# A change to a kernel

A Trainium2 kernel in raw Bass. Each change is traced through the code before it is run; then its result is given, and at the end why.

## The inputs

From the reference program:

~~~python
kernel_name = 'mk_conv_attn_hybrid_d2_conv_nchw256_r4_12e807'
~~~

The reference program's inputs, by name, type and shape:

~~~text
x: float32 [4, 64, 16, 16]
L0_conv_w1: float32 [16, 64]
L0_conv_gamma: float32 [16]
L0_conv_beta: float32 [16]
L0_conv_mean: float32 [16]
L0_conv_var: float32 [16]
L0_conv_w2: float32 [196, 16]
L0_conv_b2: float32 [196]
L0_conv_wp: float32 [64, 64]
L1_attn_Wq: float32 [64, 512]
L1_attn_Wk: float32 [64, 512]
L1_attn_Wv: float32 [64, 512]
L1_attn_Wo: float32 [512, 64]
L1_ffn_Wr: float32 [64, 8]
L1_ffn_br: float32 [8]
L1_ffn_W1: float32 [8, 64, 128]
L1_ffn_b1: float32 [8, 128]
L1_ffn_W2: float32 [8, 128, 64]
L1_ffn_b2: float32 [8, 64]
L1_ffn_gamma: float32 [64]
L1_ffn_beta: float32 [64]
~~~

## The kernel

This version passes the check below. Parts that the changes do not touch are left out, as marked.

~~~python
from contextlib import ExitStack
import concourse.bass as bass
from concourse import mybir
F32 = mybir.dt.float32
BF16 = mybir.dt.bfloat16
I32 = mybir.dt.int32
U32 = mybir.dt.uint32
ALU = mybir.AluOpType
ACT = mybir.ActivationFunctionType
AX = mybir.AxisListType
P = 128
B, C, H, W = 4, 64, 16, 16
HW = H * W
BH = B // 2
TOK = P
NS = HW // TOK
NT = BH * NS * 2
NQ = BH * NS
K = 7
PAD = K // 2
GC = 16
G = C // GC
CR = C // 4
QUAD = 32
GPAIR = QUAD // GC
HP = H // 2
WINR = K + 1
TAP0 = 2 * W - 1
TAPS = TAP0 + P + 1
EDGES = [*range(PAD), *range(W - PAD, W)]
PARTS = [(1, 1), (1, 2), (1, 3), (2, 1), (2, 2), (3, 1)]
BIAS0 = CR * len(PARTS)
HEADS = 8
EXP = 8
FF = 128
TOPK = 2
CAPACITY = -(-B * HW * 5 // (4 * EXP))
EPS = 1e-5
BANK = 512
NBANK = 8
C_ID, C_REP, C_PAIR, C_BLK, C_MASK = 0, P, 2 * P, 3 * P, 4 * P
C_GROUP = C_MASK + 4
C_MEAN = C_GROUP + 2 * GPAIR
C_END = C_MEAN + 1
VPARTS, GPART = (slice(0, 2), slice(2, 5)), slice(5, HEADS)
WARM = {"start": 7, "group": 4, "taps": 3, "reduced": 1, "bands": 4, "half": 1, "products": 0, "norm1": 2, "gk": 2, "scores": 3, "softmax": 2, "softmax_end": 0, "z": 2, "m": 3, "output": 2, "norm2": 2, "routing0": 6, "routing1": 6, "second": 0}
CHUNKS = [
    ("gn", "V"), ("w1T", "A"), ("w2T", "A"), ("wrep", "V"), ("y0", "A"), ("bn", "V"), ("y1", "A"),
    ("x0", "A"), ("x1", "A"), ("x2", "A"), ("x3", "A"),
    ("wpT", "A"),
    ("w0", "A"), ("w1", "A"), ("w2", "V"), ("w3", "A"), ("w4", "V"), ("w5", "A"), ("w6", "V"), ("w7", "A"),
    ("t0", "O"), ("t1", "O"), ("t2", "O"), ("t3", "O"), ("d0", "V"), ("d1", "V"), ("d2", "V"), ("d3", "V"),
    ("wvT", "A"), ("b1T", "A"),
    ("gram", "V"), ("eT", "A"), ("gk0", "V"), ("gk1", "A"), ("gks", "V"), ("attn0", "A"), ("attn1", "A"), ("astat", "V"),
    ("o0", "O"), ("o1", "O"), ("o2", "O"), ("z0", "V"), ("z1", "A"), ("z2", "V"), ("z3", "A"), ("m", "V"), ("o3", "O"),
    ("t2T", "A"), ("fT", "A"), ("fsum", "V"), ("logits", "V"),
    ("h0", "A"), ("h1", "A"), ("h2", "A"), ("h3", "A"), ("h4", "A"), ("h5", "A"),
    ("h6", "A"), ("h7", "A"), ("ffn0", "V"), ("ffn1", "V"), ("ffn2", "V"), ("ffn3", "V"), ("nT0", "V"), ("nT1", "V"),
]
INDEX = {name: j for j, (name, _) in enumerate(CHUNKS)}
FIRST = [(t, k, l) for t in range(BH) for k in range(TOPK) for l in range(2)]
E_ACT = [("product", 0), ("product", 1), ("read", 0), ("root", 0), ("product", 2), ("read", 1), ("apply", 0), ("root", 1),
         ("product", 3), ("read", 2), ("apply", 1), ("root", 2), ("read", 3), ("apply", 2), ("root", 3), ("apply", 3)]
E_DVE = [("product", 0), ("product", 1), ("stats", 0), ("moments", 0), ("product", 2), ("invert", 0), ("shift", 0), ("stats", 1),
         ("apply", 0), ("moments", 1), ("product", 3), ("invert", 1), ("shift", 1), ("stats", 2), ("apply", 1), ("moments", 2),
         ("invert", 2), ("shift", 2), ("stats", 3), ("apply", 2), ("moments", 3), ("invert", 3), ("shift", 3), ("apply", 3)]
def reads_until(j):
    return sum(1 for _, r in CHUNKS[:j + 1] if r == CHUNKS[j][1])
def build(nc, d, out):
    with ExitStack() as ctx:
        def sb(name, shape, dt=F32):
            return ctx.enter_context(nc.sbuf_tensor(name, shape, dt))
        def sem(name):
            return ctx.enter_context(nc.semaphore(name))
        consts = sb("consts", [P, C_END])
        ident = consts[:, C_ID:C_ID + P]
        rep = consts[:, C_REP:C_REP + P]
        pair = consts[:, C_PAIR:C_PAIR + P]
        blk = consts[:, C_BLK:C_BLK + P]
# ... lines 80 to 84 left out
        zeros = sb("zeros", [P, BANK], BF16)
        w1 = sb("w1", [CR, C])
        bnv = sb("bnv", [CR, 4])
        bn_ab = sb("bn_ab", [CR + 1, 2])
        bn_t = sb("bn_t", [CR, 4])
        w2l = sb("w2l", [K * K, G, CR + 1])
        w2T = sb("w2T", [CR + 1, G * K * K])
        w2a = sb("w2a", [P, G * K * K], BF16)
        w2r = sb("w2r", [P, G * K * K])
        w2b = sb("w2b", [P, G * K * K], BF16)
# ... lines 95 to 112 left out
        xp = sb("xp", [P, BH, H + 2 * PAD, W])
# ... lines 114 to 120 left out
        w1T = sb("w1T", [P, P])
        taps = sb("taps", [P, G, 1 + len(EDGES), TAPS], BF16)
        bns = sb("bns", [P, 2])
        yf = sb("yf", [P, W, 2, 2, BH * HP])
# ... lines 125 to 135 left out
        gk = sb("gk", [P, BH, HEADS, C])
# ... lines 137 to 145 left out
        prob = sb("prob", [P, HEADS, BH, C])
# ... lines 147 to 170 left out
        ps = ctx.enter_context(nc.psum_tensor("ps", [P, NBANK, BANK], F32))
        def bank(name):
            return ps[:, INDEX[name] % NBANK, :]
        written = sem("psum_written")
        read_v = sem("psum_read_by_vector")
        read_a = sem("psum_read_by_scalar")
# ... lines 177 to 181 left out
        made = {k: sem("sb_" + k) for k in (
            "w2c", "taps", "bns", "bnab", "bn_var", "bn_std", "gmv", "g_var", "g_std", "xn", "yf", "ya", "yc", "d_a", "e_g", "e_nb", "attn_in",
            "gram_a", "m_a", "wks", "wqs", "qk", "c", "cr", "ast", "a_var", "a_std", "asq", "a", "amax", "prob", "rr", "wos_g", "wos_v", "ar",
            "rl", "logit", "exp1", "logit2", "exp2", "dtop", "etop", "pick", "picked", "w1s", "w2s", "b2s", "fb", "res", "gate",
            "e", "f", "n", "f_g", "n_g", "e_rs", "f_rs", "n_rs", "f_nb", "n_nb", "attn_out", "u", "e_var", "e_std", "f_var", "f_std", "n_var", "n_std")}
        block = ctx.enter_context(nc.Block())
        def tap_view(g, v, lo, hi):
            at = TAP0 - PAD
            return taps[:, g, v, at:at + K * W].rearrange("p (i j) -> p i j", j=W)[:, :, lo:hi]
        def wait_chunk(eng, name):
            eng.wait_ge(written, INDEX[name] + 1)
        def wait_read(eng, name):
            j = INDEX[name]
            eng.wait_ge({"V": read_v, "A": read_a, "O": read_o}[CHUNKS[j][1]], reads_until(j))
        def involution_reads(eng, copy, names, read):
            for name in names:
                wait_chunk(eng, name)
                src = bank(name)
                if name == "wpT":
                    copy(wpT[:, :], src[:, 0:C]).then_inc(read, 1)
                    continue
                i = int(name[1:])
                if name[0] == "x":
                    t_, q = divmod(4 * i, HP)
                    copy(xw[:, t_, q:q + 4, :], src).then_inc(read, 1)
                else:
                    g, w0 = i % G, 8 * (i // G)
                    copy(wt[:, :, :, :, :, g, w0:w0 + 8].rearrange("p l t q r w -> p (l t q) r w"),
                         src.rearrange("p (w r q) -> p q r w", w=8, r=2)).then_inc(read, 1)
        def read_product(eng, copy, i, quads, done):
            t_, s = divmod(i, NS)
            wait_chunk(eng, f"d{i}")
            for q in quads:
                r = slice(q * QUAD, (q + 1) * QUAD)
                g = q * GPAIR % G
                ins = copy(dsb[r, :, t_, 8 * s:8 * s + 8, :].rearrange("p g h w -> p h g w"),
                           bank(f"d{i}")[r, :].rearrange("p (h g w) -> p h g w", h=8, g=G)[:, :, g:g + GPAIR, :])
            ins.then_inc(done, 1)
        def edge_taps(copy, v, done):
            w = EDGES[v - 1]
            lo, hi = max(0, PAD - w), min(K, W + PAD - w)
            at = TAP0 - PAD
            dst = taps[:, :, v, at:at + K * W].rearrange("p g (i j) -> p g i j", j=W)[:, :, :, lo:hi]
            copy(dst, w2c[:, :, :, lo:hi]).then_inc(done, 1)
        @block.sync
        def _(sp):
            sp.dma_start(x[:, :, :], d["x"].rearrange("(t u) c h w -> (u c) t (h w)", t=BH)).then_inc(dma["x"], 16)
            for i, name in enumerate(("gamma", "beta", "mean", "var")):
                sp.dma_start(bnv[:, i:i + 1], d["L0_conv_" + name].rearrange("(c o) -> c o", o=1)).then_inc(dma["bn"], 16)
            sp.dma_start(w2l[:, :, 0:CR], d["L0_conv_w2"].rearrange("(g k) c -> k g c", g=G)).then_inc(dma["w2"], 16)
            sp.dma_start(w2l[:, :, CR:CR + 1], d["L0_conv_b2"].rearrange("(g k o) -> k g o", g=G, o=1), allow_slow_non_contiguous=True).then_inc(dma["w2"], 16)
            sp.dma_start(wp[:, :], d["L0_conv_wp"]).then_inc(dma["wp"], 16)
            for l in range(2):
# ... lines 235 to 253 left out
        def _(pool):
            def zero(ap, name):
                return pool.memset(ap, 0.0).then_inc(const[name], 1)
# ... lines 257 to 266 left out
            pool.wait_ge(made["w2c"], 1)
            pool.wait_ge(const["taps"], 2)
            for v in (1, 2):
                edge_taps(pool.tensor_copy, v, made["taps"])
            zero(gram[:, :, :], "gram")
            zero(m[:, :, :, :], "m")
# ... lines 273 to 276 left out
            def wide(v):
                return v.unsqueeze(3).to_broadcast([P, GPART.stop - GPART.start, BH, C])
            pool.wait_ge(made["amax"], 2)
            pool.tensor_tensor(ac[:, GPART, :, :], a[:, GPART, :, :], wide(amax[:, GPART, :]), ALU.subtract).then_inc(made["c"], 1)
            pool.wait_ge(made["c"], 1)
            pool.wait_ge(made["ar"], 1)
            pool.tensor_tensor(ac[:, GPART, :, :], ac[:, GPART, :, :], wide(ar[:, GPART, :]), ALU.mult).then_inc(made["cr"], 1)
            pool.wait_ge(made["rr"], len(VPARTS) + 1)
            pool.wait_ge(dma["wo"], 32)
            pool.tensor_tensor(wos[:, GPART, :, :], wo[:, GPART, :].unsqueeze(2).to_broadcast([P, GPART.stop - GPART.start, BH, C]),
                               wide(rsum[:, GPART, :]), ALU.mult).then_inc(made["wos_g"], 1)
            pool.wait_ge(made["f"], NQ)
            pool.wait_ge(made["f_g"], NQ)
# ... lines 290 to 294 left out
        def _(act):
            act.dma_start(consts[:, :], d["consts"]).then_inc(dma["const"], 16)
            act.dma_start(w1[:, :], d["L0_conv_w1"]).then_inc(dma["w1"], 16)
            act.preload_act_table(ACT.Sqrt)
            def copy(dst, src):
                return act.activation(dst, src, ACT.Copy)
            def root(k, i):
                _, mv, sd, _ = norms[k]
                act.wait_ge(made[k + "_var"], i + 1)
                act.activation(sd[:, 2 * i:2 * i + 2], mv[:, 2 * i:2 * i + 2, 1], ACT.Sqrt, bias=eps[:, :]).then_inc(made[k + "_std"], 1)
            def apply(k, dst, src, i):
                _, _, sd, nb = norms[k]
                j = 2 * i + 1
                act.wait_ge(made[k + "_nb"], i + 1)
                act.activation(dst[:, j, :], src[:, j, :], ACT.Identity, scale=sd[:, j:j + 1], bias=nb[:, i:i + 1]).then_inc(made[k + "_g"], 1)
            def read_input(i):
                act.wait_ge(made["attn_in"], i + 1)
                copy(t[:, 2 * i:2 * i + 2, :], bank(f"t{i}")[:, 0:P]).then_inc(read_o, 1)
            def read_output(i):
                act.wait_ge(made["attn_out"], i + 1)
                copy(t2[:, 2 * i:2 * i + 2, :], bank(f"o{i}")[:, 0:P]).then_inc(read_o, 1)
            act.wait_ge(const["eps"], 1)
            act.wait_ge(dma["bn"], 64)
            act.activation(bn_t[:, 0:1], bnv[:, 3:4], ACT.Sqrt, bias=eps[0:CR, :]).then_inc(made["bn_std"], 1)
            act.wait_ge(made["g_var"], 1)
            act.activation(gr[:, :], gd[:, :], ACT.Sqrt, bias=eps[:, :]).then_inc(made["g_std"], 1)
            wait_chunk(act, "w1T")
            copy(w1T[:, :], bank("w1T")[:, 0:P]).then_inc(read_a, 1)
            wait_chunk(act, "w2T")
            copy(w2T[:, :], bank("w2T")[0:CR + 1, 0:G * K * K]).then_inc(read_a, 1)
            act.wait_ge(made["bns"], 1)
            for half in range(2):
                for l in range(2):
                    if half == 0:
                        wait_chunk(act, f"y{l}")
                    ws = slice(8 * half, 8 * half + 8)
                    last = act.activation(yf[:, ws, :, l, :].rearrange("p w r q -> p q r w"),
                                          bank(f"y{l}").rearrange("p (q r w) -> p q r w", r=2, w=W)[:, :, :, ws], ACT.Relu,
                                          bias=bns[:, 1:2], scale=bns[:, 0:1])
                    last.then_inc(made["yf"] if half == 0 else read_a, 1)
            ws = slice(W // 2, W)
            wait_read(act, "y1")
            copy(ya[:, ws, :, :, :].rearrange("p w r l q -> p (w r l q)"), yf[:, ws, :, :, :].rearrange("p w r l q -> p (w r l q)")).then_inc(made["ya"], 1)
            act.wait_ge(made["w2c"], 1)
            act.wait_ge(const["taps"], 2)
            for v in (3, 4):
                edge_taps(copy, v, made["taps"])
            involution_reads(act, copy, [c for c, r in CHUNKS[INDEX["x0"]:INDEX["w7"] + 1] if r == "A"], read_a)
            for step, i in E_ACT:
                if step == "product":
                    read_product(act, copy, i, (2, 3), made["d_a"])
                elif step == "read":
                    read_input(i)
                elif step == "root":
                    root("e", i)
                else:
                    apply("e", e, t, i)
            wait_chunk(act, "wvT")
            copy(wvT[:, :, :], bank("wvT")[:, 0:HEADS // 2 * C]).then_inc(read_a, 1)
            wait_chunk(act, "b1T")
            copy(fb1T[:, :], bank("b1T")[:, 0:EXP]).then_inc(read_a, 1)
            act.wait_ge(const["gram"], 1)
            wait_chunk(act, "gram")
            copy(gram[C:, :, C:], bank("gram")[C:, 0:BH * P].rearrange("p (t q) -> p t q", t=BH)[:, :, C:]).then_inc(made["gram_a"], 1)
            wait_chunk(act, "eT")
            copy(eT[:, :, :], bank("eT")).then_inc(read_a, 1)
            wait_chunk(act, "gk1")
            copy(gk[:, 1, :, :], bank("gk1")).then_inc(read_a, 1)
            for i in range(2):
                hs = slice(i * HEADS // 2, (i + 1) * HEADS // 2)
                wait_chunk(act, f"attn{i}")
                act.activation(asq[:, hs, :, :], bank(f"attn{i}"), ACT.Square).then_inc(made["asq"], 1)
            for i in range(2):
                hs = slice(i * HEADS // 2, (i + 1) * HEADS // 2)
                copy(a[:, hs, :, :], bank(f"attn{i}")).then_inc(read_a, 1)
            act.wait_ge(made["a_var"], 1)
            act.activation(ar[:, :, :], asc[:, 1, :, :], ACT.Sqrt, bias=eps[:, :]).then_inc(made["a_std"], 1)
            act.preload_act_table(ACT.Exp)
            for j, part in enumerate(VPARTS):
                act.wait_ge(made["ast"], j + 1)
                act.activation(prob[:, part, :, :], ac[:, part, :, :], ACT.Exp).then_inc(made["prob"], 1)
            act.wait_ge(made["cr"], 1)
            act.activation(prob[:, GPART, :, :], ac[:, GPART, :, :], ACT.Exp).then_inc(made["prob"], 1)
            act.preload_act_table(ACT.Sqrt)
            for i in range(2):
                wait_chunk(act, f"z{2 * i + 1}")
                copy(z[:, 1, 2 * i:2 * i + 2, :, :], bank(f"z{2 * i + 1}")[:, 0:BANK // 2]).then_inc(read_a, 1)
            act.wait_ge(const["m"], 1)
            wait_chunk(act, "m")
            copy(m[C:, :, 1, :], bank("m")[C:, 0:BH * C].rearrange("p (t j) -> p t j", t=BH)).then_inc(made["m_a"], 1)
            for i in range(NQ):
                read_output(i)
# ... lines 387 to 396 left out
            wait_chunk(act, "t2T")
            act.activation(t2T[:, :, :], bank("t2T"), ACT.Identity, bias=gb[:, 1:2]).then_inc(read_a, 1)
            wait_chunk(act, "fT")
            copy(fT[:, :, :], bank("fT")).then_inc(read_a, 1)
            wait_read(act, "logits")
            act.activation(rt[:, 1, :, :], rt[:, 0, :, :], ACT.Exp).then_inc(made["exp1"], 1)
# ... lines 403 to 408 left out
            _, chosen = nc.values_load_multi_w_load_instructions(
                pick[0:1, :, :].rearrange("p b k -> p (b k)"), engines=[act.engine], min_val=0, max_val=EXP - 1,
                skip_runtime_bounds_check_because="pick keeps the low three bits only, so it is below EXP")
            act.wait_ge(read_a, reads_until(INDEX["b1T"]))
            for i, (t_, k, l) in enumerate(FIRST):
                b = 2 * t_ + l
                wait_chunk(act, f"h{i}")
                act.activation(h[:, b, k, :], bank(f"h{i}")[:, 0:HW], ACT.Gelu, bias=fb1T[:, bass.ds(chosen[TOPK * b + k], 1)]).then_inc(read_a, 1)
            act.preload_act_table(ACT.Sqrt)
            root("n", 0)
# ... lines 419 to 426 left out
        def _(dve):
            steps = [0]
            def mark(ins):
                steps[0] += 1
                ins.then_inc(v_seq, 1)
            def after_mark():
                dve.wait_ge(v_seq, steps[0])
            def link(ins):
                mark(ins)
                after_mark()
            def newton(cases):
                for r, _, tmp in cases:
                    ins = dve.tensor_tensor(tmp, r, r, ALU.mult)
                link(ins)
                for _, v, tmp in cases:
                    ins = dve.scalar_tensor_tensor(tmp, tmp, -0.5, v, ALU.mult, ALU.mult)
                link(ins)
                for r, _, tmp in cases:
                    ins = dve.scalar_tensor_tensor(r, tmp, 1.5, r, ALU.add, ALU.mult)
                link(ins)
            counted = {}
            def stats(k, src, i):
                for j in (2 * i, 2 * i + 1):
                    ins = dve.bn_stats(norms[k][0][:, j, :], src[:, j, :])
                mark(ins)
                counted[k, i] = steps[0]
            def moments(k, i):
                st, mv, _, _ = norms[k]
                dve.wait_ge(v_seq, counted[k, i])
                dve.bn_aggr(mv[:, 2 * i, :], st[:, 2 * i, :])
                dve.bn_aggr(mv[:, 2 * i + 1, :], st[:, 2 * i + 1, :]).then_inc(made[k + "_var"], 1)
            def invert(k, i):
                sd = norms[k][2][:, 2 * i:2 * i + 2]
                dve.wait_ge(made[k + "_std"], i + 1)
                dve.reciprocal(sd, sd).then_inc(made[k + "_rs"], 1)
            def shift(k, i):
                _, mv, sd, nb = norms[k]
                j = 2 * i + 1
                dve.wait_ge(made[k + "_var"], i + 1)
                dve.wait_ge(made[k + "_rs"], i + 1)
                dve.scalar_tensor_tensor(nb[:, i:i + 1], mv[:, j, 0:1], -1.0, sd[:, j:j + 1], ALU.mult, ALU.mult).then_inc(made[k + "_nb"], 1)
            def apply(k, dst, src, i, tiles=1):
                _, mv, sd, _ = norms[k]
                dve.wait_ge(made[k + "_var"], i + 1)
                dve.wait_ge(made[k + "_rs"], i + 1)
                for j in range(2 * i, 2 * i + tiles):
                    ins = dve.tensor_scalar(dst[:, j, :], src[:, j, :], mv[:, j, 0:1], sd[:, j:j + 1], ALU.subtract, ALU.mult)
                ins.then_inc(made[k], 1)
            def add_output(i):
                dve.wait_ge(made["fb"], i // NS + 1)
                wait_chunk(dve, f"ffn{i}")
                dve.tensor_tensor(u[:, 2 * i:2 * i + 2, :].rearrange("p i c -> p (i c)"), bank(f"ffn{i}")[:, 0:P],
                                  fb[:, 2 * i:2 * i + 2, :].rearrange("p i c -> p (i c)"), ALU.add).then_inc(read_v, 1)
            dve.memset(eps[:, :], EPS).then_inc(const["eps"], 1)
            dve.memset(zeros[:, :], 0.0).then_inc(const["zeros"], 1)
            dve.memset(ones[:, :], 1.0).then_inc(const["ones"], 1)
            dve.memset(bn_ab[:, 0:1], 0.0)
            link(dve.memset(bn_ab[:, 1:2], 1.0))
            dve.memset(taps[:, G // 2:, :, :], 0.0).then_inc(const["taps"], 1)
            dve.wait_ge(dma["x"], 16)
            for i in range(BH):
                ins = dve.bn_stats(gst[:, i, :], x[:, i, :])
            link(ins)
            for i in range(BH):
                ins = dve.bn_aggr(gmv[:, i, :], gst[:, i, :])
            ins.then_inc(made["gmv"], 1)
            dve.wait_ge(made["gmv"], 1)
            wait_chunk(dve, "gn")
            dve.tensor_copy(gs[:, :, :], bank("gn")[:, 0:2 * BH]).then_inc(read_v, 1)
            dve.wait_ge(read_v, reads_until(INDEX["gn"]))
            link(dve.tensor_tensor(gd[:, :], gmv[:, :, 0], gs[:, :, 0], ALU.subtract))
            link(dve.tensor_tensor(gd[:, :], gd[:, :], gd[:, :], ALU.mult))
            dve.tensor_tensor(gd[:, :], gd[:, :], gs[:, :, 1], ALU.add).then_inc(made["g_var"], 1)
            dve.wait_ge(made["g_var"], 1)
            dve.tensor_scalar(gve[:, :], gd[:, :], EPS, None, ALU.add)
            dve.wait_ge(dma["bn"], 64)
            dve.tensor_scalar(bn_t[:, 3:4], bnv[:, 3:4], EPS, None, ALU.add)
            dve.wait_ge(made["bn_std"], 1)
            dve.reciprocal(bn_t[:, 1:2], bn_t[:, 0:1])
            dve.wait_ge(made["g_std"], 1)
            link(dve.reciprocal(gr[:, :], gr[:, :]))
            newton([(gr[:, :], gve[:, :], gn_t[:, :]), (bn_t[:, 1:2], bn_t[:, 3:4], bn_t[:, 2:3])])
            mark(dve.tensor_tensor(bn_ab[0:CR, 0:1], bnv[:, 0:1], bn_t[:, 1:2], ALU.mult))
            for i in range(BH):
                dve.tensor_scalar(xp[:, i, PAD:PAD + H, :], x[:, i, :].rearrange("p (h w) -> p h w", h=H),
                                  gs[:, i, 0:1], gr[:, i:i + 1], ALU.subtract, ALU.mult).then_inc(made["xn"], 1)
                after_mark()
                if i == 0:
                    mark(dve.tensor_tensor(bn_t[:, 2:3], bnv[:, 2:3], bn_ab[0:CR, 0:1], ALU.mult))
                else:
                    dve.tensor_tensor(bn_ab[0:CR, 1:2], bnv[:, 1:2], bn_t[:, 2:3], ALU.subtract).then_inc(made["bnab"], 1)
            dve.wait_ge(dma["const"], 16)
            wait_chunk(dve, "wrep")
            src = bank("wrep")[:, 0:G * K * K]
            link(dve.tensor_copy(w2a[:, :], src))
            dve.scalar_tensor_tensor(w2r[:, :], w2a[:, :], mask[:, 2:3], src, ALU.mult, ALU.add).then_inc(read_v, 1)
            dve.wait_ge(read_v, reads_until(INDEX["wrep"]))
            link(dve.tensor_copy(w2b[:, :], w2r[:, :]))
            wait_chunk(dve, "bn")
            dve.tensor_copy(bns[:, :], bank("bn")[:, 0:2]).then_inc(made["bns"], 1)
            dve.wait_ge(made["bns"], 1)
            dve.sem_inc(read_v, 1)
            dve.scalar_tensor_tensor(w2c[:, :, :, :].rearrange("p g i j -> p (g i j)"), w2b[:, :], mask[:, 3:4], w2r[:, :], ALU.mult, ALU.add).then_inc(made["w2c"], 1)
            dve.wait_ge(made["w2c"], 1)
            dve.wait_ge(const["taps"], 2)
            at = TAP0 - PAD
            dve.tensor_copy(taps[:, :, 0, at:at + K * W].rearrange("p g (i j) -> p g i j", j=W)[:, :, :, 0:K], w2c[:, :, :, :]).then_inc(made["taps"], 1)
            for v in (5, 6):
                edge_taps(dve.tensor_copy, v, made["taps"])
            def split_y(half):
                ws = slice(8 * half, 8 * half + 8)
                def flat(v):
                    return v[:, ws, :, :, :].rearrange("p w r l q -> p (w r l q)")
                if half == 0:
                    dve.wait_ge(made["yf"], 2)
                    link(dve.tensor_copy(flat(ya), flat(yf)))
                else:
                    dve.wait_ge(made["ya"], 1)
                link(dve.scalar_tensor_tensor(flat(yr), flat(ya), mask[:, 0:1], flat(yf), ALU.mult, ALU.add))
                link(dve.tensor_copy(flat(yb), flat(yr)))
                dve.scalar_tensor_tensor(flat(yc), flat(yb), mask[:, 1:2], flat(yr), ALU.mult, ALU.add).then_inc(made["yc"], 1)
            mine = [c for c, r in CHUNKS[INDEX["x0"]:INDEX["w7"] + 1] if r == "V"]
            split_y(0)
            split_y(1)
            involution_reads(dve, dve.tensor_copy, mine, read_v)
            dve.wait_ge(dma["wq"], 32)
            dve.wait_ge(dma["wk"], 32)
            dve.reduce_sum(wks[:, :], wk[:, :].rearrange("p (h e) -> p h e", h=HEADS), AX.X).then_inc(made["wks"], 1)
            for l in range(2):
                r = slice(l * C, (l + 1) * C)
                dve.reduce_sum(wqs[r, :], wq[r, :, l, :], AX.X).then_inc(made["wqs"], 1)
            for step, i in E_DVE:
                if step == "product":
                    read_product(dve, dve.tensor_copy, i, (0, 1), read_v)
                elif step == "stats":
                    wait_read(dve, f"t{i}")
                    stats("e", t, i)
                elif step == "moments":
                    moments("e", i)
                elif step == "invert":
                    invert("e", i)
                elif step == "shift":
                    shift("e", i)
                else:
                    apply("e", e, t, i)
            dve.wait_ge(const["gram"], 1)
            wait_chunk(dve, "gram")
            gr_ps = bank("gram")[:, 0:BH * P].rearrange("p (t q) -> p t q", t=BH)
            dve.tensor_copy(gram[0:C, :, 0:C], gr_ps[0:C, :, 0:C]).then_inc(read_v, 1)
            wait_chunk(dve, "gk0")
            dve.tensor_copy(gk[:, 0, :, :], bank("gk0")).then_inc(read_v, 1)
            dve.wait_ge(made["wqs"], 2)
            wait_chunk(dve, "gks")
            dve.tensor_tensor(ast[:, 0, :, :], bank("gks")[:, 0:BH * HEADS].rearrange("p (t h) -> p h t", t=BH),
                              wqs[:, :].unsqueeze(2).to_broadcast([P, HEADS, BH]), ALU.mult).then_inc(read_v, 1)
            def wide(v, part):
                return v[:, part, :].unsqueeze(3).to_broadcast([P, part.stop - part.start, BH, C])
            def row_sums(part):
                return dve.reduce_sum(rsum[:, part, :], prob[:, part, :, :], AX.X)
            def invert_sums(part):
                dve.reciprocal(rsum[:, part, :], rsum[:, part, :]).then_inc(made["rr"], 1)
            def scale_wo(part):
                return dve.tensor_tensor(wos[:, part, :, :], wo[:, part, :].unsqueeze(2).to_broadcast([P, part.stop - part.start, BH, C]),
                                         wide(rsum, part), ALU.mult).then_inc(made["wos_v"], 1)
            for i in range(2):
                hs = slice(i * HEADS // 2, (i + 1) * HEADS // 2)
                dve.wait_ge(made["asq"], i + 1)
                ins = dve.reduce_sum(ast[:, 1, hs, :], asq[:, hs, :, :], AX.X)
            ins.then_inc(made["a"], 1)
            wait_read(dve, "attn0")
            dve.reduce_max(amax[:, 0:HEADS // 2, :], a[:, 0:HEADS // 2, :, :], AX.X).then_inc(made["amax"], 1)
            wait_chunk(dve, "astat")
            dve.tensor_copy(asc[:, :, :, :], bank("astat")[:, 0:4 * HEADS]).then_inc(read_v, 1)
            dve.wait_ge(read_v, reads_until(INDEX["astat"]))
            mu, v = asc[:, 0, :, :].rearrange("p h t -> p (h t)"), asc[:, 1, :, :].rearrange("p h t -> p (h t)")
            link(dve.tensor_tensor(mu, mu, mu, ALU.mult))
            dve.tensor_tensor(v, v, mu, ALU.subtract).then_inc(made["a_var"], 1)
            wait_read(dve, "attn1")
            dve.reduce_max(amax[:, HEADS // 2:, :], a[:, HEADS // 2:, :, :], AX.X).then_inc(made["amax"], 1)
            dve.wait_ge(made["a_std"], 1)
            dve.reciprocal(ar[:, :, :], ar[:, :, :]).then_inc(made["ar"], 1)
            dve.wait_ge(made["amax"], 2)
            both = slice(0, GPART.start)
            link(dve.tensor_tensor(ac[:, both, :, :], a[:, both, :, :], wide(amax, both), ALU.subtract))
            dve.wait_ge(made["ar"], 1)
            for part in VPARTS:
                dve.tensor_tensor(ac[:, part, :, :], ac[:, part, :, :], wide(ar, part), ALU.mult).then_inc(made["ast"], 1)
            dve.wait_ge(made["prob"], 1)
            link(row_sums(VPARTS[0]))
            invert_sums(VPARTS[0])
            dve.wait_ge(made["rr"], 1)
            dve.wait_ge(dma["wo"], 32)
            scale_wo(VPARTS[0])
            dve.wait_ge(made["prob"], 2)
            link(row_sums(VPARTS[1]))
            invert_sums(VPARTS[1])
            dve.wait_ge(made["rr"], 2)
            scale_wo(VPARTS[1])
            dve.wait_ge(made["prob"], 3)
            link(row_sums(GPART))
            invert_sums(GPART)
            for i in range(2):
                wait_chunk(dve, f"z{2 * i}")
                dve.tensor_copy(z[:, 0, 2 * i:2 * i + 2, :, :], bank(f"z{2 * i}")[:, 0:BANK // 2]).then_inc(read_v, 1)
            dve.wait_ge(const["m"], 1)
            wait_chunk(dve, "m")
            dve.tensor_copy(m[0:C, :, 0, :], bank("m")[0:C, 0:BH * C].rearrange("p (t j) -> p t j", t=BH)).then_inc(read_v, 1)
            for step, i in (stats, 0), (stats, 1), (moments, 0), (stats, 2), (moments, 1), (invert, 0), (stats, 3), (shift, 0), (invert, 1), (moments, 2), \
                    (apply, 0), (shift, 1), (moments, 3), (apply, 1), (invert, 2), (invert, 3), (shift, 2), (shift, 3), (apply, 2), (apply, 3):
                if step is stats:
                    wait_read(dve, f"o{i}")
                    stats("f", t2, i)
                elif step is apply:
                    apply("f", f, t2, i)
                else:
                    step("f", i)
            wait_chunk(dve, "fsum")
            dve.wait_ge(dma["wr"], 32)
            dve.tensor_tensor(rl[:, :, :, :].rearrange("p t l e -> p t (l e)"), wr[:, :, :].rearrange("p l e -> p (l e)").unsqueeze(1).to_broadcast([P, BH, 2 * EXP]),
                              bank("fsum")[:, 0:BH].unsqueeze(2).to_broadcast([P, BH, 2 * EXP]), ALU.mult).then_inc(read_v, 1)
            L, E = rt[:, 0, :, :], rt[:, 1, :, :]
            def over(v):
                return v.unsqueeze(2).to_broadcast([P, B, EXP])
            mx, sm, ld, sc = rs[:, 0, 0:B], rs[:, 1, 0:B], rs[:, 2, :], rs[:, 3, :]
            wait_chunk(dve, "logits")
            logits = bank("logits")[:, 0:B * EXP].rearrange("p (b e) -> p b e", b=B)
            link(dve.reduce_max(mx, logits, AX.X))
            dve.tensor_tensor(L, logits, over(mx), ALU.subtract).then_inc(read_v, 1)
            dve.wait_ge(made["exp1"], 1)
            link(dve.reduce_sum(sm, E, AX.X))
            link(dve.reciprocal(sm, sm))
            link(dve.tensor_tensor(E, E, over(sm), ALU.mult))
            link(dve.reduce_sum(ld, E.rearrange("p b e -> p e b"), AX.X))
            link(dve.reciprocal(ld, ld))
            link(dve.tensor_scalar(sc, ld, float(CAPACITY) / HW, 1.0, ALU.mult, ALU.min))
            dve.tensor_tensor(L, E, sc.unsqueeze(1).to_broadcast([P, B, EXP]), ALU.mult).then_inc(made["logit2"], 1)
            dve.wait_ge(made["exp2"], 1)
            for b in range(B):
                ins = dve.max(top[:, b, :], E[:, b, :])
            mark(ins)
            mark(dve.reduce_sum(sm, E, AX.X))
            after_mark()
            dve.reciprocal(sm, sm)
            dve.tensor_tensor(rs[:, 5, 0:B], top[:, :, 1], top[:, :, 0], ALU.subtract)
            for b in range(B):
                ins = dve.max_index(topi[:, b, :], top[:, b, :], E[:, b, :])
            link(ins)
            dve.tensor_scalar(pick[:, :, :], topi[:, :, 0:TOPK], EXP - 1, None, ALU.bitwise_and).then_inc(made["pick"], 1)
            dve.tensor_tensor(rs[:, 4, 0:B], rs[:, 5, 0:B], sm, ALU.mult).then_inc(made["dtop"], 1)
# ... lines 676 to 701 left out
            def result(i):
                wait_read(dve, "t2T")
                dve.wait_ge(dma["gb"], 64)
                wait_chunk(dve, f"nT{i}")
                dve.scalar_tensor_tensor(res[:, i, :], bank(f"nT{i}")[:, 0:HW], gb[:, 0:1], t2T[:, i, :], ALU.mult, ALU.add).then_inc(made["res"], 1)
            for step, i in (add_output, 0), (stats, 0), (add_output, 1), (moments, 0), (stats, 1), (invert, 0), (moments, 1), (shift, 0), (apply, 0), \
                    (add_output, 2), (invert, 1), (stats, 2), (shift, 1), (apply, 1), (moments, 2), (add_output, 3), (invert, 2), (stats, 3), \
# ... lines 709 to 714 left out
                elif step is apply:
                    apply("n", n, u, i)
                    if i == NQ - 2:
                        result(0)
                else:
                    step("n", i)
            result(1)
        @block.tensor
        def _(pe):
            def begin(name):
                j = INDEX[name]
                if j >= NBANK:
                    wait_read(pe, CHUNKS[j - NBANK][0])
                return bank(name)
            def mm(dst, lhsT, rhs, start=True, stop=True):
                return pe.matmul(dst, lhsT, rhs, start=start, stop=stop)
            def keep_warm(name, n):
                dst = begin(name)
                for _ in range(n):
                    mm(dst, zeros[:, 0:P], zeros[:, :])
            pe.wait_ge(const["zeros"], 1)
            keep_warm("gn", WARM["start"])
            dst = begin("gn")
            pe.wait_ge(dma["const"], 16)
            pe.wait_ge(made["gmv"], 1)
            mm(dst[:, 0:2 * BH], pair, gmv[:, :, :]).then_inc(written, 1)
            keep_warm("w1T", WARM["group"])
            dst = begin("w1T")
            pe.wait_ge(dma["w1"], 16)
            pe.wait_ge(dma["const"], 16)
            for l in range(2):
                ins = mm(dst[l * C:(l + 1) * C, 0:P], w1[:, :], rep[0:CR, :])
            ins.then_inc(written, 1)
            dst = begin("w2T")
            pe.wait_ge(dma["w2"], 32)
            for g in range(G):
                ins = mm(dst[0:CR + 1, g * K * K:(g + 1) * K * K], w2l[:, g, :], ident[0:K * K, 0:K * K])
            ins.then_inc(written, 1)
            keep_warm("wrep", WARM["taps"])
            dst = begin("wrep")
            wait_read(pe, "w2T")
            mm(dst[:, 0:G * K * K], rep[0:CR + 1, :], w2T[:, :]).then_inc(written, 1)
            wait_read(pe, "w1T")
            pe.wait_ge(made["xn"], BH)
            for l in range(2):
                r = slice(l * C, (l + 1) * C)
                mm(begin(f"y{l}"), w1T[r, :], xp[r, :, PAD:PAD + H, :]).then_inc(written, 1)
                if l == 0:
                    dst = begin("bn")
                    pe.wait_ge(made["bnab"], 1)
                    mm(dst[:, 0:2], rep[0:CR + 1, :], bn_ab[:, :]).then_inc(written, 1)
            keep_warm("x0", WARM["reduced"])
            pe.wait_ge(const["xp"], 2)
            for i in range(4):
                dst = begin(f"x{i}")
                for j in range(4):
                    t_, q = divmod(4 * i + j, HP)
                    ins = pe.transpose(dst[:, j * P:(j + 1) * P], xp[:, t_, 2 * q:2 * q + WINR, :], ident)
                ins.then_inc(written, 1)
            dst = begin("wpT")
            pe.wait_ge(dma["wp"], 16)
            for l in range(2):
                ins = mm(dst[l * C:(l + 1) * C, 0:C], wp[:, :], ident[0:C, 0:C])
            ins.then_inc(written, 1)
            keep_warm("w0", WARM["bands"])
            pe.wait_ge(made["taps"], 1 + len(EDGES))
            for half in range(2):
                if half == 1:
                    keep_warm("w4", WARM["half"])
                pe.wait_ge(made["yc"], half + 1)
                dsts = [begin(f"w{G * half + g}") for g in range(G)]
                for g in range(G):
                    for w in range(8 * half, 8 * half + 8):
                        v = EDGES.index(w) + 1 if w in EDGES else 0
                        for r in range(2):
                            at = TAP0 - W * r - w
                            c0 = ((w - 8 * half) * 2 + r) * 2 * BH * HP
                            ins = mm(dsts[g][:, c0:c0 + 2 * BH * HP], taps[:, g, v, at:at + P], yc[:, w, r, :, :])
                    ins.then_inc(written, 1)
            for i in range(NQ):
                t_, s = divmod(i, NS)
                mm(begin(f"t{i}")[:, 0:P], x[:, t_, s * TOK:(s + 1) * TOK], ident, True, False).then_inc(written, 1)
            keep_warm("t0", WARM["products"])
            wait_read(pe, "w6")
            wait_read(pe, "w7")
            def group_product(i):
                t_, s = divmod(i, NS)
                dst = begin(f"d{i}")
                for j in range(4):
                    q = 4 * s + j
                    for l in range(2):
                        ins = mm(dst[l * C:(l + 1) * C, j * P:(j + 1) * P], xw[:, t_, q, l * C:(l + 1) * C], wt[:, l, t_, q, :, :, :])
                ins.then_inc(written, 1)
            def project(i):
                t_, s = divmod(i, NS)
                wait_read(pe, f"d{i}")
                pe.wait_ge(made["d_a"], i + 1)
                for g in range(GPAIR):
                    ins = mm(bank(f"t{i}")[:, 0:P], dsb[:, g, t_, 8 * s:8 * s + 8, :], wpg[:, g, :, :], False, g == GPAIR - 1)
                ins.then_inc(made["attn_in"], 1)
            group_product(0)
# ... lines 816 to 829 left out
            for i in range(NQ):
# ... lines 831 to 834 left out
                if i == NQ - 1:
                    last.then_inc(written, 1)
                ins = pe.transpose(eT_[:, i * P:(i + 1) * P], e[:, 2 * i:2 * i + 2, :], ident)
                if i == NQ - 1:
# ... lines 839 to 844 left out
            for t_ in range(BH):
                mm(begin(f"gk{t_}"), gram[:, t_, :], wk[:, :]).then_inc(written, 1)
            dst = begin("gks")
            pe.wait_ge(made["wks"], 1)
# ... lines 849 to 865 left out
            pe.wait_ge(made["a"], 1)
            mm(dst[:, 0:4 * HEADS], blk, ast[:, :, :, :]).then_inc(written, 1)
            wait_read(pe, "t3")
            for i, (name, count) in enumerate((("a_var", 1), ("ar", 1), ("prob", 1))):
                pe.wait_ge(made[name], count)
                mm(begin(f"o{i}")[:, 0:P], ident, t[:, 2 * i:2 * i + 2, :], True, False).then_inc(written, 1)
                keep_warm("z0", WARM["softmax"])
            keep_warm("z0", WARM["softmax_end"])
# ... lines 874 to 902 left out
            for i in range(NQ):
                t_, s = divmod(i, NS)
                if i == NQ - 1:
                    mm(begin(f"o{i}")[:, 0:P], ident, t[:, 2 * i:2 * i + 2, :], True, False).then_inc(written, 1)
                mm(bank(f"o{i}")[:, 0:P], eT[:, t_, s * TOK:(s + 1) * TOK], m[:, t_, :, :], False, True).then_inc(made["attn_out"], 1)
            dst = begin("t2T")
            for i in range(NQ):
# ... lines 910 to 915 left out
            for i in range(NQ):
# ... lines 917 to 920 left out
                if i == NQ - 1:
                    last.then_inc(written, 1)
                ins = mm(fsum_[:, t_:t_ + 1], f[:, 2 * i:2 * i + 2, :], meanw, s == 0, s == NS - 1)
                if i == NQ - 1:
# ... lines 925 to 931 left out
            wait_read(pe, "fsum")
            mm(dst, ones[:, :], rl[:, :, :, :], False, True).then_inc(written, 1)
            for i in range(2):
                pe.wait_ge(made[("exp1", "logit2")[i]], 1)
                keep_warm("h0", WARM["routing%d" % i])
            wait_read(pe, "fT")
            for i, (t_, k, l) in enumerate(FIRST):
                r = slice(l * C, (l + 1) * C)
                pe.wait_ge(made["w1s"], i + 1)
                mm(begin(f"h{i}")[:, 0:HW], w1s[r, t_, k, :], fT[r, t_, :]).then_inc(written, 1)
            for i in range(NQ):
                t_, s = divmod(i, NS)
# ... lines 944 to 960 left out
NAMES = ["x", "L0_conv_w1", "L0_conv_gamma", "L0_conv_beta", "L0_conv_mean", "L0_conv_var", "L0_conv_w2", "L0_conv_b2",
# ... lines 962 to 973 left out
    for row, (yp, wp_) in enumerate(parts):
# ... lines 975 to 978 left out
def kernel(**inputs):
    import numpy as np
    import concourse.bacc as bacc
    from concourse.bass_utils import run_bass_kernel_spmd
    nc = bacc.Bacc("TRN2", target_bir_lowering=False, num_devices=1)
    arrays = {"in_" + k: np.ascontiguousarray(inputs[k]) for k in NAMES}
    arrays["in_consts"] = shape_constants(np)
    dram = {k[3:]: nc.dram_tensor(k, v.shape, F32, kind="ExternalInput").ap() for k, v in arrays.items()}
    out = nc.dram_tensor("out", (B, C, H, W), F32, kind="ExternalOutput").ap()
    build(nc, dram, out)
    r = run_bass_kernel_spmd(nc, [arrays], core_ids=[0])
    return r.results[0]["out"]
~~~

## The check

Each version is built for the chip and then run in the instruction-level simulator with its race detector on. The run must end, and the outputs must be finite and agree with the reference within bounds. A version can fail by a data race, a semaphore race, a deadlock, NaN or inf, wrong values, a read of memory that it has not written, or a refusal by the build. The simulator fills memory that was never written with NaN and refuses most reads of bytes that still belong to an earlier tile.

## Change 1, to the kernel above

~~~diff
--- before.py
+++ after.py
@@ -43,9 +43,9 @@
 C_MEAN = C_GROUP + 2 * GPAIR
 C_END = C_MEAN + 1
 VPARTS, GPART = (slice(0, 2), slice(2, 5)), slice(5, HEADS)
-WARM = {"start": 7, "group": 4, "taps": 3, "reduced": 1, "bands": 4, "half": 1, "products": 0, "norm1": 2, "gk": 2, "scores": 3, "softmax": 2, "softmax_end": 0, "z": 2, "m": 3, "output": 2, "norm2": 2, "routing0": 6, "routing1": 6, "second": 0}
+WARM = {"start": 7, "group": 4, "taps": 3, "reduced": 1, "bands": 4, "half": 1, "products": 0, "norm1": 1, "gk": 2, "scores": 3, "softmax": 2, "softmax_end": 0, "z": 4, "m": 2, "output": 2, "norm2": 2, "routing0": 6, "routing1": 6, "second": 0}
 CHUNKS = [
-    ("gn", "V"), ("w1T", "A"), ("w2T", "A"), ("wrep", "V"), ("y0", "A"), ("bn", "V"), ("y1", "A"),
+    ("gn", "V"), ("w1T", "A"), ("w2T", "A"), ("wrep", "V"), ("bn", "A"), ("y0", "A"), ("y1", "A"),
     ("x0", "A"), ("x1", "A"), ("x2", "A"), ("x3", "A"),
     ("wpT", "A"),
     ("w0", "A"), ("w1", "A"), ("w2", "V"), ("w3", "A"), ("w4", "V"), ("w5", "A"), ("w6", "V"), ("w7", "A"),
@@ -322,16 +322,15 @@
             copy(w1T[:, :], bank("w1T")[:, 0:P]).then_inc(read_a, 1)
             wait_chunk(act, "w2T")
             copy(w2T[:, :], bank("w2T")[0:CR + 1, 0:G * K * K]).then_inc(read_a, 1)
-            act.wait_ge(made["bns"], 1)
+            wait_chunk(act, "bn")
+            copy(bns[:, :], bank("bn")[:, 0:2]).then_inc(read_a, 1)
+            wait_read(act, "bn")
             for half in range(2):
-                for l in range(2):
-                    if half == 0:
-                        wait_chunk(act, f"y{l}")
-                    ws = slice(8 * half, 8 * half + 8)
-                    last = act.activation(yf[:, ws, :, l, :].rearrange("p w r q -> p q r w"),
-                                          bank(f"y{l}").rearrange("p (q r w) -> p q r w", r=2, w=W)[:, :, :, ws], ACT.Relu,
-                                          bias=bns[:, 1:2], scale=bns[:, 0:1])
-                    last.then_inc(made["yf"] if half == 0 else read_a, 1)
+                wait_chunk(act, f"y{half}")
+                ws = slice(W // 2 * half, W // 2 * (half + 1))
+                act.activation(yf[:, ws, :, :, :].rearrange("p w r l q -> p w r (l q)"),
+                               bank(f"y{half}").rearrange("p (m r w) -> p w r m", r=2, w=W // 2), ACT.Relu,
+                               bias=bns[:, 1:2], scale=bns[:, 0:1]).then_inc(read_a, 1)
             ws = slice(W // 2, W)
             wait_read(act, "y1")
             copy(ya[:, ws, :, :, :].rearrange("p w r l q -> p (w r l q)"), yf[:, ws, :, :, :].rearrange("p w r l q -> p (w r l q)")).then_inc(made["ya"], 1)
@@ -518,14 +517,11 @@
             dve.wait_ge(dma["const"], 16)
             wait_chunk(dve, "wrep")
             src = bank("wrep")[:, 0:G * K * K]
-            link(dve.tensor_copy(w2a[:, :], src))
+            mark(dve.tensor_copy(w2a[:, :], src))
+            after_mark()
             dve.scalar_tensor_tensor(w2r[:, :], w2a[:, :], mask[:, 2:3], src, ALU.mult, ALU.add).then_inc(read_v, 1)
             dve.wait_ge(read_v, reads_until(INDEX["wrep"]))
             link(dve.tensor_copy(w2b[:, :], w2r[:, :]))
-            wait_chunk(dve, "bn")
-            dve.tensor_copy(bns[:, :], bank("bn")[:, 0:2]).then_inc(made["bns"], 1)
-            dve.wait_ge(made["bns"], 1)
-            dve.sem_inc(read_v, 1)
             dve.scalar_tensor_tensor(w2c[:, :, :, :].rearrange("p g i j -> p (g i j)"), w2b[:, :], mask[:, 3:4], w2r[:, :], ALU.mult, ALU.add).then_inc(made["w2c"], 1)
             dve.wait_ge(made["w2c"], 1)
             dve.wait_ge(const["taps"], 2)
@@ -538,7 +534,7 @@
                 def flat(v):
                     return v[:, ws, :, :, :].rearrange("p w r l q -> p (w r l q)")
                 if half == 0:
-                    dve.wait_ge(made["yf"], 2)
+                    wait_read(dve, "y0")
                     link(dve.tensor_copy(flat(ya), flat(yf)))
                 else:
                     dve.wait_ge(made["ya"], 1)
@@ -620,10 +616,11 @@
             dve.wait_ge(made["prob"], 2)
             link(row_sums(VPARTS[1]))
             invert_sums(VPARTS[1])
+            dve.wait_ge(made["prob"], 3)
+            mark(row_sums(GPART))
             dve.wait_ge(made["rr"], 2)
             scale_wo(VPARTS[1])
-            dve.wait_ge(made["prob"], 3)
-            link(row_sums(GPART))
+            after_mark()
             invert_sums(GPART)
             for i in range(2):
                 wait_chunk(dve, f"z{2 * i}")
@@ -755,14 +752,16 @@
             wait_read(pe, "w2T")
             mm(dst[:, 0:G * K * K], rep[0:CR + 1, :], w2T[:, :]).then_inc(written, 1)
             wait_read(pe, "w1T")
+            dst = begin("bn")
+            pe.wait_ge(made["bnab"], 1)
+            mm(dst[:, 0:2], rep[0:CR + 1, :], bn_ab[:, :]).then_inc(written, 1)
             pe.wait_ge(made["xn"], BH)
-            for l in range(2):
-                r = slice(l * C, (l + 1) * C)
-                mm(begin(f"y{l}"), w1T[r, :], xp[r, :, PAD:PAD + H, :]).then_inc(written, 1)
-                if l == 0:
-                    dst = begin("bn")
-                    pe.wait_ge(made["bnab"], 1)
-                    mm(dst[:, 0:2], rep[0:CR + 1, :], bn_ab[:, :]).then_inc(written, 1)
+            for half in range(2):
+                dst = begin(f"y{half}")
+                for l in range(2):
+                    r = slice(l * C, (l + 1) * C)
+                    ins = mm(dst[:, l * HW:(l + 1) * HW], w1T[r, :], xp[r, :, PAD:PAD + H, W // 2 * half:W // 2 * (half + 1)])
+                ins.then_inc(written, 1)
             keep_warm("x0", WARM["reduced"])
             pe.wait_ge(const["xp"], 2)
             for i in range(4):
~~~

### Trace

1. The diff, in order.
 - WARM: `norm1` 2→1, `z` 2→4, `m` 3→2. Only the number of filler matmuls changes.
 - CHUNKS: `bn` moves to index 4 and to reader A; `y0` becomes 5, `y1` stays 6.
 - ACT: it now copies `bn` into `bns` itself. The four Relu activations become two, one per width half; semaphore `read_a`.
 - DVE: `link` of `w2a` is spelled as mark plus after_mark; the `bns` copy and the `sem_inc(read_v, 1)` go.
 - DVE `split_y(0)`: waits on `read_a` through `y0` instead of `made["yf"]`.
 - DVE softmax tail: `row_sums(GPART)` moves before `scale_wo(VPARTS[1])`.
 - PE: `bn` is issued before the y matmuls; `y{half}` now holds both l in one bank, 256 columns each.

2. WARM. `keep_warm` does `begin(name)` and zero matmuls into a bank about to be written. The `z`, `m` and `norm1` call lines are partly left out. A changed count alters no semaphore, since `keep_warm` has no `then_inc`.

3. Is the `written` count still in step? PE increments are gn 1, w1T 2, w2T 3, wrep 4, bn 5, y0 6, y1 7, then x0 8. `wait_chunk` gives bn 5, y0 6, y1 7. These agree with the new list.

4. Reader counts. In A: w1T 1, w2T 2, bn 3, y0 4, y1 5, x0 6. ACT issues its `read_a` increments in that order: w1T, w2T, the `bns` copy, Relu half 0, Relu half 1, then `involution_reads`. In V: gn 1, wrep 2, w2 3. DVE increments gn and wrep; the removed `sem_inc` belonged to bn, which is no longer V. The totals match, so later thresholds are met exactly.

5. Bank reuse. `begin` waits on index j−8. x1 (8) waits gn, x2 w1T, x3 w2T, wpT (11) wrep, w0 (12) bn at `read_a` ≥ 3, w1 (13) y0 at 4, w2 (14) y1 at 5. Each is the last read of that bank, because the Relu now reads the whole of `bank(f"y{half}")` in one instruction. No early overwrite.

6. Who writes `bns` before the Relu reads it? `copy(bns[:, :], bank("bn")[:, 0:2]).then_inc(read_a, 1)` followed by `wait_read(act, "bn")`, which needs `read_a` ≥ 3. Same-engine order is closed by that wait. The copy reads PSUM and writes SBUF on ScalarE, which is legal.

7. Could the earlier `bn` deadlock? PE waits `made["bnab"]` ≥ 1. DVE raises it in the i == 1 trip after `xn`; its needs are gn (already issued by PE), `bn_std` and `g_std`. ACT gives both before it waits for w1T. None needs `bn` or y. No cycle.

8. Layout of y. For half 1, rhs is `xp[r, :, PAD:PAD + H, 8:16]`: 64 partitions, 2·16·8 = 256 columns in order (t, h, w). `dst[:, l * HW:(l + 1) * HW]` is 0:256 and 256:512, exactly 512 fp32, one bank. The view `"p (m r w) -> p w r m"` with r=2, w=8 has m = 32 = (l, t, h//2). The output `"p w r l q -> p w r (l q)"` is 8×2×32, with q = t·8 + h//2. At l=1, t=0, h=3, w=2 the column is 256+24+2 = 282; 282 = m·16 + r·8 + w gives m=17, r=1, w=2, and (l q) = 16+1 = 17. The values go to the right places.

9. `split_y`. Half 0 waits `read_a` ≥ 4, after Relu half 0 wrote `yf[:, 0:8]`. Half 1 waits `made["ya"]`, whose ACT copy follows `wait_read(act, "y1")` at 5. Both RAW edges are present, and neither half's columns overlap the other's.

10. Softmax tail. `mark(row_sums(GPART))` sets step n after `prob` ≥ 3. `scale_wo(VPARTS[1])` waits `rr` ≥ 2 and touches `rsum[:, 2:5]`, while the sums write `rsum[:, 5:8]`. `after_mark()` waits n before `invert_sums(GPART)` because no mark intervenes. Prob 3 depends on Pool's `cr`, which Pool issues before it waits `rr`. The reordering is sound, and `rr` still reaches 3.

11. The two y matmuls in one bank. For half 0:
 - l=0: lhsT `w1T[0:64, :]`, rhs `xp[0:64, ...]`, output bank 5, partitions 0–127, columns 0:256.
 - l=1: lhsT `w1T[64:128, :]`, rhs `xp[64:128, ...]`, output bank 5, partitions 0–127, columns 256:512.
 Contraction is 64 rows, so l=0 sits in array rows 0–63 and l=1 in rows 64–127: two row tiles of one tiling mode. Is anything between them? Only the second carries `then_inc(written, 1)`, and there is no wait in the l loop. PE queue order is the only order.

12. Does queue order suffice? The Trainium skill's PSUM page says that different row tiles may not access one PSUM bank at the same time, that software must synchronise them, and that two such writes into one bank × quadrant raise a collision, with wrong sums in the small cases. The TensorE page says that tiles in different row groups run concurrently, starting a few ns apart. Columns being disjoint does not help: the unit is bank × quadrant, and both outputs cover all four quadrants.

13. Did the version before have this? It wrote `begin(f"y{l}")`: l=0 to bank 4, l=1 to bank 6, one row tile per bank. The h matmuls do likewise: `w1s[r, t_, k, :]` alternates l, each into its own `h{i}` bank though only 256 columns are used. In the new y loop that separation is gone. The `start=True` of l=1 clears only bits, and nothing accumulates there, so that part is harmless.

14. Other PE neighbours. `bn` uses rows 0–16 into bank 4, then y0 l=0 goes to bank 5: different banks. y0 l=1 (rows 64–127, bank 5) and y1 l=0 (rows 0–63, bank 6) also differ. `keep_warm` before `w1T` and `wrep` uses all 128 rows, which overlap the rows of the matmul that follows, so those are not disjoint row tiles.

15. Weighing. Counts, layouts, bank reuse and waits close. One fault remains: two unordered row-tile writes into bank 5, and again into bank 6, on every schedule. The values themselves would be right if the writes were serial, so the forecast is a reported PSUM bank conflict, met at y0. The remaining doubt is whether the check flags matmul pairs by row tile.

Verdict before the run: it fails with a data race (chance of passing: 27 in 100).

### Result

The version failed with a data race.

~~~text
PsumBankConflict: PSUM bank conflict (core 0): PE WRITE(ps) and the earlier PE WRITE(ps) both use PSUM bank 5, partitions 0-31, and nothing orders them: the earlier instruction is PE instruction #24 and engine PE is only synchronized with PE instructions through #18. PSUM collision: two Tensor Engine matmuls from different row tiles (stationary operands at SBUF partitions 0 and 64, tiling mode 64x128) write the same PSUM bank quadrant (partitions 0-127 and 0-127) without ordering. The PE array runs different row tiles of one tiling mode concurrently; on trn2 this is NRT error 1004 (PSUM_COLLISION) at 4 or more fp32 columns per matmul and silently wrong sums at 1-2 columns.
Prior Instruction I-941 :  PE Matmult wait:S[sb_xn]>=2 out=[dt.float32@ps_set+2560:[[4096, 128], [1, 256]]] in=[dt.float32@xp_set+48:[[704, 64], [352, 2], [16, 16], [1, 8]], dt.float32@w1T_set:[[128, 64], [1, 128]]] start_tensor_calc=True stop_tensor_calc=True tile_size=(64, 128) tile_position=(0, 0) 
Current Instruction I-942 :  PE Matmult out=[dt.float32@ps_set+2816:[[4096, 128], [1, 256]]] in=[dt.float32@xp_set+45104:[[704, 64], [352, 2], [16, 16], [1, 8]], dt.float32@w1T_set+8192:[[128, 64], [1, 128]]] start_tensor_calc=True stop_tensor_calc=True tile_size=(64, 128) tile_position=(64, 0)  update:S[psum_written]++1
~~~

## Trying a fix

Step 11 found it: I-941 (`w1T` at partition 0) and I-942 (partition 64) are y0's l=0 and l=1, both in bank 5; bank 6 would follow. A repair must order l=1 after l=0's completion; a semaphore does so and keeps the merged bank.

~~~diff
--- before.py
+++ after.py
@@ -757,10 +757,12 @@
             mm(dst[:, 0:2], rep[0:CR + 1, :], bn_ab[:, :]).then_inc(written, 1)
             pe.wait_ge(made["xn"], BH)
-            for half in range(2):
-                dst = begin(f"y{half}")
-                for l in range(2):
-                    r = slice(l * C, (l + 1) * C)
-                    ins = mm(dst[:, l * HW:(l + 1) * HW], w1T[r, :], xp[r, :, PAD:PAD + H, W // 2 * half:W // 2 * (half + 1)])
-                ins.then_inc(written, 1)
+            dsts = [begin(f"y{half}") for half in range(2)]
+            for l in range(2):
+                r = slice(l * C, (l + 1) * C)
+                if l == 1:
+                    pe.wait_ge(made["yf"], 2)
+                for half in range(2):
+                    mm(dsts[half][:, l * HW:(l + 1) * HW], w1T[r, :],
+                       xp[r, :, PAD:PAD + H, W // 2 * half:W // 2 * (half + 1)]).then_inc(made["yf"] if l == 0 else written, 1)
             keep_warm("x0", WARM["reduced"])
             pe.wait_ge(const["xp"], 2)
~~~

Both l=0 matmuls raise `made["yf"]`, which the change left without a printed user, and PE waits for 2 before either l=1 matmul. Banks 5 and 6 each see ordered writes, and `written` still reaches 6 for y0 and 7 for y1. The l=0 pair shares a row tile, as does the l=1 pair. Left-out lines might use `yf`, or a later fault may have been hidden; both look unlikely. Chance of passing: 90 in 100.

The patched version passed the check.

The pass confirms that a completion wait between the l=0 and l=1 matmuls removes the reported conflict; the patched version was not run on a chip. The patch cures the fault and keeps the merged banks and two activations. It gives up row-tile overlap, and waiting for 2 also holds y0's l=1 behind y1's l=0, although these use different banks. The sentence before the run that a repair must order l=1 after l=0's completion is too strict: a separate bank for each l, as before the change, would also remove the conflict, but it would give up the merged banks.

## Why change 1 failed

The Trainium skill's PSUM page gives the deciding rule: writes from different row tiles of one tiling mode into one bank × quadrant must be ordered by software, and disjoint columns do not help. Before the change, a separate bank for each l protected these lines.

A chip would be harmed: the skill reports error 1004 at 4 or more fp32 columns per matmul, and here there are 256. This kernel on a chip was not run.

The trace in hindsight. Steps 11 to 13 decided it, and they hold. The doubt in step 15, whether the check flags matmul pairs by row tile, is settled: it does. The failing run stopped at bank 5, so it did not reach the same pair in bank 6; the patched version orders both pairs. Step 2 rested in part on left-out `keep_warm` call lines.

To carry over. When matmuls with stationary operands at different start partitions write one PSUM bank, check whether they are different row tiles of one tiling mode writing the same bank × quadrant; disjoint columns and queue order do not separate such a pair, while a completion wait or a bank of its own for each row tile does.
